# Tail of the gated feed-forward layer: order of the last down projections, and the scaling, residual add and store of the last two batches

A Trainium2 kernel in raw Bass, reviewed for correctness before it was run.

## The reference

~~~python
import numpy as np
import jax
import jax.numpy as jnp
def _softmax(x, axis=-1):
    return jax.nn.softmax(x, axis=axis)
def _gelu(x):
    return jax.nn.gelu(x, approximate=True)
def _silu(x):
    return jax.nn.silu(x)
def _sigmoid(x):
    return jax.nn.sigmoid(x)
def _layernorm(x, axis=-1, eps=1e-05):
    m = jnp.mean(x, axis=axis, keepdims=True)
    v = jnp.var(x, axis=axis, keepdims=True)
    return (x - m) / jnp.sqrt(v + eps)
def _scatter_add(tgt, idx, src, axis=0):
    return tgt.at[idx].add(src)
def _segment_sum(src, seg, n):
    return jax.ops.segment_sum(src, seg, n)
kernel_name = 'mk_seq_preln_d2_jaxref_r8_526a00'
def setup_inputs(seed: int=0):
    np.random.seed(seed)
    _w = jnp.asarray
    def _L0_attn_setup():
        import jax, jax.numpy as jnp
        import numpy as np
        B, S, HID = (1, 512, 256)
        NH, NKV, D = (16, 4, 128)
        QPG = NH // NKV
        GROUP = (QPG + 2) * D
        TOTAL = NKV * GROUP
        key = jax.random.key(seed)
        k0, k1, k2 = jax.random.split(key, 3)
        x = jax.random.normal(k0, (B, S, HID), dtype=jnp.float32)
        weight_qkv = jax.random.normal(k1, (TOTAL, HID), dtype=jnp.float32) * 0.02
        weight_proj = jax.random.normal(k2, (HID, NH * D), dtype=jnp.float32) * 0.02
        return {'x': x, 'weight_qkv': weight_qkv, 'weight_proj': weight_proj}
    _L0_attn_in = _L0_attn_setup()
    def _L0_ffn_setup():
        import jax, jax.numpy as jnp
        import numpy as np
        LN_EPS = 1e-05
        Q_EPS = 1e-05
        def ternary_quantize(w):
            scale = jnp.mean(jnp.abs(w))
            return jnp.clip(jnp.round(w / (scale + Q_EPS)), -1.0, 1.0)
        def layernorm(x, gamma, beta):
            mu = jnp.mean(x, axis=-1, keepdims=True)
            var = jnp.mean(jnp.square(x - mu), axis=-1, keepdims=True)
            return (x - mu) * jax.lax.rsqrt(var + LN_EPS) * gamma + beta
        key = jax.random.key(seed)
        k_x, k_w = jax.random.split(key)
        B, S, D_IN, D_OUT = (4, 256, 256, 256)
        x = jax.random.normal(k_x, (B, S, D_IN), dtype=jnp.float32)
        std = np.sqrt(2.0 / D_OUT).astype(np.float32)
        weight = jax.random.normal(k_w, (D_OUT, D_IN), dtype=jnp.float32) * std
        bias = jnp.zeros((D_OUT,), dtype=jnp.float32)
        ln_gamma = jnp.ones((D_IN,), dtype=jnp.float32)
        ln_beta = jnp.zeros((D_IN,), dtype=jnp.float32)
        return {'x': x, 'weight': weight, 'bias': bias, 'ln_gamma': ln_gamma, 'ln_beta': ln_beta}
    _L0_ffn_in = _L0_ffn_setup()
    def _L1_attn_setup():
        import jax, jax.numpy as jnp
        import numpy as np
        ROPE_THETA = 10000.0
        def rope(t, rot_dim):
            S = t.shape[-2]
            half = rot_dim // 2
            inv_freq = 1.0 / ROPE_THETA ** (jnp.arange(0, rot_dim, 2, dtype=jnp.float32) / rot_dim)
            freqs = jnp.arange(S, dtype=jnp.float32)[:, None] * inv_freq[None, :]
            freqs = jnp.repeat(freqs, 2, axis=-1)
            cos, sin = (jnp.cos(freqs), jnp.sin(freqs))
            t_rot, t_pass = (t[..., :rot_dim], t[..., rot_dim:])
            x = t_rot.reshape(*t_rot.shape[:-1], half, 2)
            rh = jnp.stack([-x[..., 1], x[..., 0]], axis=-1).reshape(t_rot.shape)
            t_rot = t_rot * cos + rh * sin
            return jnp.concatenate([t_rot, t_pass], axis=-1)
        def feature_map(x):
            norm = jnp.sqrt(jnp.sum(x * x, axis=-1, keepdims=True))
            return x / jnp.maximum(norm, 1e-12)
        key = jax.random.key(seed)
        kx, kwi, kwo = jax.random.split(key, 3)
        B, S, D = (8, 512, 256)
        scale = 0.02
        return {'X': jax.random.normal(kx, (B, S, D), dtype=jnp.float32), 'W_in': jax.random.normal(kwi, (3 * D, D), dtype=jnp.float32) * scale, 'b_in': jnp.zeros((3 * D,), dtype=jnp.float32), 'W_out': jax.random.normal(kwo, (D, D), dtype=jnp.float32) * scale, 'b_out': jnp.zeros((D,), dtype=jnp.float32)}
    _L1_attn_in = _L1_attn_setup()
    def _L1_ffn_setup():
        import jax, jax.numpy as jnp
        import numpy as np
        DIM = 256
        HID = 704
        ZERO_POINT = 128.0
        def _qlinear(x, wq, scale):
            W = (wq.astype(jnp.float32) - ZERO_POINT) * scale[:, None]
            return jnp.einsum('bsd,hd->bsh', x, W)
        key = jax.random.key(seed)
        ks = jax.random.split(key, 7)
        B, S = (4, 256)
        sg = jax.random.uniform(ks[1], (HID,)) * (0.02 / np.sqrt(DIM)) + 0.0001
        su = jax.random.uniform(ks[3], (HID,)) * (0.02 / np.sqrt(DIM)) + 0.0001
        sd = jax.random.uniform(ks[5], (DIM,)) * (0.02 / np.sqrt(HID)) + 0.0001
        return {'x': jax.random.normal(ks[0], (B, S, DIM), dtype=jnp.float32), 'wq_gate': jax.random.randint(ks[2], (HID, DIM), 0, 32, dtype=jnp.int32), 's_gate': sg, 'wq_up': jax.random.randint(ks[4], (HID, DIM), 0, 32, dtype=jnp.int32), 's_up': su, 'wq_down': jax.random.randint(ks[6], (DIM, HID), 0, 32, dtype=jnp.int32), 's_down': sd}
    _L1_ffn_in = _L1_ffn_setup()
    _d = {'L0_attn_x': _L0_attn_in['x'], 'L0_attn_weight_qkv': _L0_attn_in['weight_qkv'], 'L0_attn_weight_proj': _L0_attn_in['weight_proj'], 'L0_ffn_weight': _L0_ffn_in['weight'], 'L0_ffn_bias': _L0_ffn_in['bias'], 'L0_ffn_ln_gamma': _L0_ffn_in['ln_gamma'], 'L0_ffn_ln_beta': _L0_ffn_in['ln_beta'], 'L1_attn_W_in': _L1_attn_in['W_in'], 'L1_attn_b_in': _L1_attn_in['b_in'], 'L1_attn_W_out': _L1_attn_in['W_out'], 'L1_attn_b_out': _L1_attn_in['b_out'], 'L1_ffn_wq_gate': _L1_ffn_in['wq_gate'], 'L1_ffn_s_gate': _L1_ffn_in['s_gate'], 'L1_ffn_wq_up': _L1_ffn_in['wq_up'], 'L1_ffn_s_up': _L1_ffn_in['s_up'], 'L1_ffn_wq_down': _L1_ffn_in['wq_down'], 'L1_ffn_s_down': _L1_ffn_in['s_down']}
    _x0 = _d['L0_attn_x']
    _d['L0_attn_x'] = jax.random.normal(jax.random.fold_in(jax.random.key(seed), 1), (8, 256, 256), dtype=_x0.dtype)
    del _x0
    return _d
def reference(L0_attn_x, L0_attn_weight_qkv, L0_attn_weight_proj, L0_ffn_weight, L0_ffn_bias, L0_ffn_ln_gamma, L0_ffn_ln_beta, L1_attn_W_in, L1_attn_b_in, L1_attn_W_out, L1_attn_b_out, L1_ffn_wq_gate, L1_ffn_s_gate, L1_ffn_wq_up, L1_ffn_s_up, L1_ffn_wq_down, L1_ffn_s_down):
    def _L0_attn_ref(x, weight_qkv, weight_proj):
        import jax, jax.numpy as jnp
        import numpy as np
        B, S, HID = (1, 512, 256)
        NH, NKV, D = (16, 4, 128)
        QPG = NH // NKV
        GROUP = (QPG + 2) * D
        TOTAL = NKV * GROUP
        b, s, _ = x.shape
        qkv = jnp.einsum('bsh,ph->bsp', x, weight_qkv).reshape(b, s, NKV, GROUP)
        q = qkv[..., :QPG * D].reshape(b, s, NKV, QPG, D)
        k = qkv[..., QPG * D:(QPG + 1) * D]
        v = qkv[..., (QPG + 1) * D:]
        scale = 1.0 / jnp.sqrt(jnp.float32(D))
        scores = jnp.einsum('bsgqd,btgd->bgqst', q, k) * scale
        causal = jnp.tril(jnp.ones((s, s), dtype=bool))
        scores = jnp.where(causal, scores, jnp.finfo(scores.dtype).min)
        attn = jax.nn.softmax(scores, axis=-1)
        out = jnp.einsum('bgqst,btgd->bsgqd', attn, v)
        out = out.reshape(b, s, NH * D)
        return jnp.einsum('bse,he->bsh', out, weight_proj)
    def _L0_ffn_ref(x, weight, bias, ln_gamma, ln_beta):
        import jax, jax.numpy as jnp
        import numpy as np
        LN_EPS = 1e-05
        Q_EPS = 1e-05
        def ternary_quantize(w):
            scale = jnp.mean(jnp.abs(w))
            return jnp.clip(jnp.round(w / (scale + Q_EPS)), -1.0, 1.0)
        def layernorm(x, gamma, beta):
            mu = jnp.mean(x, axis=-1, keepdims=True)
            var = jnp.mean(jnp.square(x - mu), axis=-1, keepdims=True)
            return (x - mu) * jax.lax.rsqrt(var + LN_EPS) * gamma + beta
        xn = layernorm(x, ln_gamma, ln_beta)
        w_q = ternary_quantize(weight)
        return jnp.einsum('bsi,oi->bso', xn, w_q) + bias
    def _L1_attn_ref(X, W_in, b_in, W_out, b_out):
        import jax, jax.numpy as jnp
        import numpy as np
        ROPE_THETA = 10000.0
        def rope(t, rot_dim):
            S = t.shape[-2]
            half = rot_dim // 2
            inv_freq = 1.0 / ROPE_THETA ** (jnp.arange(0, rot_dim, 2, dtype=jnp.float32) / rot_dim)
            freqs = jnp.arange(S, dtype=jnp.float32)[:, None] * inv_freq[None, :]
            freqs = jnp.repeat(freqs, 2, axis=-1)
            cos, sin = (jnp.cos(freqs), jnp.sin(freqs))
            t_rot, t_pass = (t[..., :rot_dim], t[..., rot_dim:])
            x = t_rot.reshape(*t_rot.shape[:-1], half, 2)
            rh = jnp.stack([-x[..., 1], x[..., 0]], axis=-1).reshape(t_rot.shape)
            t_rot = t_rot * cos + rh * sin
            return jnp.concatenate([t_rot, t_pass], axis=-1)
        def feature_map(x):
            norm = jnp.sqrt(jnp.sum(x * x, axis=-1, keepdims=True))
            return x / jnp.maximum(norm, 1e-12)
        D = X.shape[-1]
        QKV = jnp.einsum('bsd,ed->bse', X, W_in) + b_in
        Q, K, V = jnp.split(QKV, 3, axis=-1)
        rot_dim = D // 2
        Q = rope(Q, rot_dim)
        K = rope(K, rot_dim)
        A = jnp.sum(feature_map(K) * V, axis=-2)
        Y = A[:, None, :] * Q
        Y = jnp.einsum('bsd,ed->bse', Y, W_out) + b_out
        return Y + X
    def _L1_ffn_ref(x, wq_gate, s_gate, wq_up, s_up, wq_down, s_down):
        import jax, jax.numpy as jnp
        import numpy as np
        DIM = 256
        HID = 704
        ZERO_POINT = 128.0
        def _qlinear(x, wq, scale):
            W = (wq.astype(jnp.float32) - ZERO_POINT) * scale[:, None]
            return jnp.einsum('bsd,hd->bsh', x, W)
        gate = _qlinear(x, wq_gate, s_gate)
        gate = jax.nn.silu(gate)
        up = _qlinear(x, wq_up, s_up)
        return _qlinear(gate * up, wq_down, s_down)
    x = L0_attn_x
    x = x + _L0_attn_ref(_layernorm(x, axis=-1), L0_attn_weight_qkv, L0_attn_weight_proj)
    x = x + _L0_ffn_ref(_layernorm(x, axis=-1), L0_ffn_weight, L0_ffn_bias, L0_ffn_ln_gamma, L0_ffn_ln_beta)
    x = x + _L1_attn_ref(_layernorm(x, axis=-1), L1_attn_W_in, L1_attn_b_in, L1_attn_W_out, L1_attn_b_out)
    x = x + _L1_ffn_ref(_layernorm(x, axis=-1), L1_ffn_wq_gate, L1_ffn_s_gate, L1_ffn_wq_up, L1_ffn_s_up, L1_ffn_wq_down, L1_ffn_s_down)
    return x
_drawn_inputs = setup_inputs
def setup_inputs(seed=0):
    import zlib
    import numpy as np
    out = dict(_drawn_inputs(seed))
    spreads = {'L0_ffn_bias': (0.0, 0.8),
     'L0_ffn_ln_gamma': (1.0, 0.2),
     'L0_ffn_ln_beta': (0.0, 0.1),
     'L1_attn_b_in': (0.0, 0.8),
     'L1_attn_b_out': (0.0, 2.0)}
    factors = {'L1_attn_W_in': 8.0,
     'L1_attn_W_out': 8.0,
     'L1_ffn_s_gate': 8.0,
     'L1_ffn_s_up': 8.0,
     'L1_ffn_s_down': 8.0}
    for name, (base, spread) in spreads.items():
        noise = np.random.default_rng([zlib.crc32(name.encode()), seed]).standard_normal(out[name].shape)
        drawn = base * np.exp(spread * noise) if base else spread * noise
        out[name] = jnp.asarray(drawn.astype(out[name].dtype))
    for name, factor in factors.items():
        out[name] = (out[name] * factor).astype(out[name].dtype)
    return out
~~~

## The kernel before

This version passed the check below.

Parts that the change does not touch are left out, as marked.

~~~python
from contextlib import ExitStack
import numpy as np
import concourse.bass as bass
from concourse import mybir
F32 = mybir.dt.float32
F32R = mybir.dt.float32r
I32 = mybir.dt.int32
ALU = mybir.AluOpType
ACT = mybir.ActivationFunctionType
AX = mybir.AxisListType
P = 128
NB = 8
S = 256
D = 256
KT = D // P
ST = S // P
NH = 16
NG = 4
DH = 128
J = NH // 2
HEADS_PER_GROUP = NH // NG
H = 64
SCALE = float(1.0 / np.sqrt(np.float32(DH)))
EPS = 1e-5
MASKED = -3.0e38
HID = 704
ZERO_POINT = 128.0
HT = -(-HID // P)
HLAST = HID - (HT - 1) * P
CH = 1024
NRAW = 7
PASSES = ((0, 0), (0, 1), (1, 0))
def build(nc, x_in, wk_in, wv_in, wq_in, wp_in, wt_in, gb_in, bias_in, bin_in, win_in, wout_in, wgu_in, sgu_in,
          wd_in, rope_in, out):
    with ExitStack() as ctx:
        def sb(name, shape, dt=F32):
            return ctx.enter_context(nc.sbuf_tensor(name, shape, dt))
        def sem(name):
            return ctx.enter_context(nc.semaphore(name))
# ... lines 40 to 103 left out
        XW = ST * (D + 1)
# ... lines 105 to 142 left out
        bank = [ctx.enter_context(nc.psum_tensor(f"bank{i}", [P, 512], F32)) for i in range(8)]
# ... lines 144 to 232 left out
        s_lkc = sem("k_cosine_products")
        s_lks = sem("k_sine_products")
        s_lr = sem("k_rope_done")
        s_lkb = sem("k_norm_bounded")
        s_lki = sem("k_inv_ready")
        s_lxs = sem("linear_xn_weighed")
        s_lG = sem("linear_token_sums_in_psum")
        s_lqe = sem("linear_q_copied")
        s_lqc = sem("q_rope_products")
        s_lqr = sem("q_rope_done")
        s_lst = sem("linear_ln_stats")
        s_lmo = sem("linear_ln_moments")
        s_lva = sem("linear_ln_variance_and_mean")
        s_lrd = sem("linear_ln_rstd")
        s_lrs = sem("linear_residual_scale")
        s_qbias = sem("q_bias_picked")
        s_guhi = sem("gate_up_weights_hi")
        s_lA = sem("A_ready")
        s_ly = sem("linear_yT_ready")
        s_lo = sem("linear_out_in_psum")
        s_la = sem("linear_added")
        s_gn = sem("gated_xn_ready")
        s_gT = sem("gated_xT_in_psum")
        s_ghi = sem("gated_xT_hi")
        s_glo = sem("gated_xT_lo")
        s_gg = sem("gate_in_psum")
        s_gu_ = sem("up_in_psum")
        s_gs = sem("gate_ready")
        s_gh = sem("hidden_ready")
        s_ghh = sem("hidden_hi")
        s_ghl = sem("hidden_lo")
        s_gd = sem("down_in_psum")
        s_gsc = sem("down_scaled")
        s_ga = sem("gated_added")
        s_gl = sem("gated_last_pair_added")
        s_zs = sem("last_gate_half_ready")
        s_zh = sem("last_hidden_half_ready")
        s_zhh = sem("last_hidden_half_hi")
        s_zhl = sem("last_hidden_half_lo")
        s_carrier = sem("wait_carrier")
        s_out = sem("out_stored")
        x_v = x_in.rearrange("b (t p) d -> b p t d", p=P)
        out_v = out.rearrange("b (t p) d -> b p t d", p=P)
        EARLY = ["k", ("q", 0)]
        LATE = ["v", ("q", 1), ("p", 0), ("q", 2), ("p", 1), ("q", 3), ("p", 2), ("p", 3)]
        CHUNKS = EARLY + LATE
        def chunk_parts(c):
            if c == "k":
                return wk_in, [big[:, a * CH:(a + 1) * CH] for a in range(2)]
            if c == "v":
                return wv_in, [big[:, (2 + a) * CH:(3 + a) * CH] for a in range(2)]
            if c[0] == "q":
                at = 4 + 2 * c[1]
                return wq_in[c[1]], [big[:, (at + a) * CH:(at + 1 + a) * CH] for a in range(2)]
            return wp_in[c[1]], [wp[:, c[1], a].rearrange("p h n -> p (h n)") for a in range(2)]
        def head_half(ap, half):
            return ap.rearrange("p (k n) -> p k n", k=KT)[:, :, half * 2 * DH:(half + 1) * 2 * DH]
        def piece(src, room, first, last, rows=P):
            return src[0:rows, first:last], [part[0:rows, first:last] for part in room], rows
        in_room = [big[:, a * 1024:(a + 1) * 1024] for a in range(2)]
        gu_room = [big[:, 3072 + a * 4 * HID:3072 + (a + 1) * 4 * HID] for a in range(2)]
        down_room = [down[:, a].rearrange("p i n -> p (i n)") for a in range(2)]
        LAYER_WEIGHTS = [
            piece(raw_in, in_room, 0, 2 * D), piece(raw_in[:, D:6 * D], in_room, 2 * D, 4 * D),
            piece(raw_gu, gu_room, 0, 2 * HID),
            piece(raw_gu, gu_room, 2 * HID, 4 * HID),
            piece(raw_d, down_room, 0, (HT - 1) * D), piece(raw_d, down_room, (HT - 1) * D, HT * D),
        ]
        IN0, IN1, GU0, GU1, DOWN0, DOWN1 = range(6)
        LANDED = {IN0: (0, 16), IN1: (0, 16), GU0: (2, 64), GU1: (2, 64), DOWN0: (3, 48), DOWN1: (3, 48)}
        INTS = (GU0, GU1, DOWN0, DOWN1)
# ... lines 304 to 325 left out
        def _(sp):
# ... lines 327 to 354 left out
            for half in range(2):
                sp.dma_start(wd[half * HLAST:(half + 1) * HLAST, HT - 1, :], wd_in[(HT - 1) * P:HID, :]).then_inc(s_rawl[3], 16)
            for b in range(NB - 2):
                sp.wait_ge(s_ga, b + 3)
                sp.dma_start(out_v[b], x[:, ST * b:ST * (b + 1), :]).then_inc(s_out, 16)
            for t in range(ST):
# ... lines 361 to 364 left out
        def _(pool):
# ... lines 366 to 377 left out
            def inv_std(call):
                wait_apart(pool, s_mo, call + 1)
                pool.tensor_scalar(variance[:, :], moments[:, :, 1], EPS, None, ALU.add).then_inc(s_var, 1)
                pool.wait_ge(s_var, call + 1)
                pool.tensor_tensor(rstd[:, :], variance[:, :], exponent[:, 0:ST], ALU.pow).then_inc(s_rs, 1)
# ... lines 383 to 402 left out
            def k_rotate(n):
# ... lines 404 to 407 left out
                pool.wait_ge(s_lsq, n + 1)
                pool.tensor_tensor(k, k_cos[q], k_sin[q], ALU.add).then_inc(s_lr, 1)
            def q_rotate(n):
                pool.wait_ge(s_lqc, n + 1)
                if n > 1:
                    pool.wait_ge(s_ly, 2 * n - 2)
                pool.tensor_tensor(q_sb[n % 2][:, 0, :].rearrange("p (t s) -> p t s", t=ST), q_cos, q_sin, ALU.add).then_inc(s_lqr, 1)
            def linear_scale(n):
                wait_apart(pool, s_lmo, n + 1)
                pool.tensor_scalar(l_variance[:, :], l_moments[:, :, 1], EPS, None, ALU.add).then_inc(s_lva, 1)
                pool.tensor_tensor(l_new[:, 0], l_moments[:, :, 0], minus_one[:, :], ALU.mult).then_inc(s_lva, 1)
                wait_apart(pool, s_lva, 2 * n + 2)
# ... lines 420 to 510 left out
                    ternary_bias(NB - 1)
                if n == 3:
                    linear_scale(NB - 2)
                if n == 4:
                    linear_scale(NB - 1)
                if n == 5:
                    pool.wait_ge(s_ln, NB - 1)
                    gated_weights_lo(GU1, 3)
                if n == NB - 2:
                    gated_inv_std()
            for n in range(NB):
                linear(n)
            q_rotate(NB - 1)
            def finish(b, q):
                xs = x[:, bass.ds(ST * b, ST), :]
                wait_apart(pool, s_gsc, b + 1)
                pool.tensor_tensor(xs, xs, scaled[q][:, :, :], ALU.add).then_inc(s_ga, 1)
            pool.sem_inc(s_ga, 2)
            def gated(m, first, last):
                if not last:
                    inv_std(NB + 2 * m + 1)
                if not first:
                    if not last:
                        wait_apart(pool, s_gn, 2 * m + 3)
                    for q in range(2):
                        finish(2 * m - 2 + q, q)
                if not last:
                    inv_std(NB + 2 * m + 2)
            gated(0, True, False)
            with pool.Fori(1, NB // 2 - 1) as m:
                gated(m, False, False)
            gated(NB // 2 - 1, False, True)
            b = NB - 2
            pool.wait_ge(s_gsc, b + 1)
            xs = x[:, ST * b:ST * (b + 1), :]
            pool.tensor_tensor(xs, xs, scaled[0][:, :, :], ALU.add).then_inc(s_ga, 1)
        def mm3(pe, out, lhs, rhs, first, last, passes=PASSES):
            for i, (a, b) in enumerate(passes):
                m = pe.matmul(out, lhs(a), rhs(b), start=first and i == 0, stop=last and i == len(passes) - 1,
                              skip_group_check=True)
            return m
        @block.tensor
        def _(pe):
            def transposes(out, src):
                for k in range(KT):
                    for t in range(ST):
                        m = pe.transpose(out[:, k * S + t * P:k * S + (t + 1) * P], src[:, t, k * P:(k + 1) * P], ident[:])
                return m
            def x_transpose(n):
                pe.wait_ge(s_xn, n + 1)
                if not (isinstance(n, int) and n == 0):
                    pe.wait_ge(*((s_ctc, 1) if isinstance(n, int) and n == 1 else (s_fa, n - 1)))
                transposes(x_bank(n), xn).then_inc(s_xTp, 1)
            def first_products(out, lhs, rhs, early_passes, late_passes, waits):
                for passes in (early_passes, late_passes):
                    if passes is late_passes:
                        pe.wait_ge(*waits)
                    for i in range(2):
                        for k in range(KT):
                            for p, (a, b) in enumerate(passes):
                                m = pe.matmul(out[:, i * S:(i + 1) * S], lhs(a, i, k), rhs(b, k),
                                              start=passes is early_passes and i + k + p == 0,
                                              stop=passes is late_passes and i + k == KT, skip_group_check=True)
                return m
            def first_k():
                pe.wait_ge(s_xhi, 1)
                pe.wait_ge(s_wsplit, 1)
                first_products(bM, lambda a, i, k: wk[:, a, k, i * DH:(i + 1) * DH], lambda a, k: xT[:, a, k, :],
                               ((0, 0), (1, 0)), ((0, 1),), (s_xlo, 1)).then_inc(s_kp, 1)
            def first_q():
                pe.wait_ge(s_whi, 3)
                first_products(bQ, lambda a, i, k: wq[:, 0, a, k, i * DH:(i + 1) * DH], lambda a, k: xT[:, a, k, :],
                               ((0, 0), (0, 1)), ((1, 0),), (s_wsplit, 3)).then_inc(s_qp, 1)
            def k_project(n, half):
                if half == 0:
                    pe.wait_ge(s_xlo, n + 1)
                else:
                    pe.wait_ge(s_klo, 2 * n + 1)
                for i in range(2):
                    g = 2 * half + i
                    for k in range(KT):
                        m = mm3(pe, bM[:, i * S:(i + 1) * S], lambda a: wk[:, a, k, g * DH:(g + 1) * DH],
# ... lines 593 to 846 left out
            def gate_and_up(m, i, weight_parts):
# ... lines 848 to 861 left out
                for g, (bank_of, done) in enumerate(((bG, s_gg), (bU, s_gu_))):
# ... lines 863 to 867 left out
                    mm.then_inc(done, 1)
            def down_project(m, i, weight_parts, half=None):
                u = HT * m + i
                if half is None:
                    pe.wait_ge(s_ghl, u + 1)
                elif i == HT - 1:
                    pe.wait_ge(s_zhl, half + 1)
                elif half == 0:
                    pe.wait_ge(s_ghl, u + 1)
# ... lines 877 to 882 left out
                for b in range(2) if half is None else (half,):
                    if i == 0 and not (isinstance(m, int) and m == 0):
                        pe.wait_ge(s_gsc, 2 * m - 1 + b)
                    for t in range(ST):
                        at = b * S + t * P
                        if i == HT - 1:
                            mm = mm3(pe, bD[b][:, t * D:(t + 1) * D], lambda a: hT[i % 3][:, 0, at:at + P],
                                     lambda a: down[:, a, i, :], False, True, ((0, 0), (0, 1))[:weight_parts])
                        else:
                            mm = mm3(pe, bD[b][:, t * D:(t + 1) * D], lambda a: hT[i % 3][:, a, at:at + P],
                                     lambda a: down[:, a, i, :], i == 0 and t == 0, False,
                                     PASSES if weight_parts == 2 else PASSES[::2])
                    if i == HT - 1:
                        mm.then_inc(s_gd, 1)
            def gated(m, first, last, weight_parts):
                for i in range(HT):
# ... lines 899 to 911 left out
            pe.wait_ge(s_const, 4)
            keep_busy(15)
            for t in range(ST):
                pe.wait_ge(s_xn0, t + 1)
                for k in range(KT):
                    m = pe.transpose(bY[:, k * S + t * P:k * S + (t + 1) * P], xn[:, t, k * P:(k + 1) * P], ident[:])
            m.then_inc(s_xTp, 1)
            keep_busy(8)
            first_k()
            first_q()
            pe.wait_ge(s_wsplit, 4)
            k_project(0, 1)
            scores(0, 0)
            q_project(0, 1)
            weights(0, late=1)
            v_project(0, 0)
            scores(0, 1)
            weights(0, late=2)
            q_project(0, 2)
            batch(0, False)
            with pe.Fori(1, NB - 1) as n:
                batch(n, False)
            batch(NB - 1, True)
            for n in range(1, NB):
                linear(n)
            def rest(weight_parts):
                gate_and_up(0, 0, weight_parts)
                gate_and_up(0, 1, weight_parts)
                linear_out(NB - 1)
                gated(0, True, False, weight_parts)
                with pe.Fori(1, NB // 2 - 1) as m:
                    gated(m, False, False, weight_parts)
                gated(NB // 2 - 1, False, True, weight_parts)
                for half in range(2):
                    for i in (HT - 2, HT - 1):
                        down_project(NB // 2 - 1, i, weight_parts, half)
            pe.wait_ge(s_flag, 1)
            flag = pe.value_load(lo_flag[0:1, 0:1])
            with pe.If(flag == 0):
                rest(1)
            with pe.Else():
                rest(2)
        @block.scalar
        def _(act):
            def hi(out, src, waits, done):
                act.wait_ge(*waits)
                act.activation(out, src, ACT.Copy).then_inc(done, 1)
            def early(i, half):
                n = CHUNKS.index(EARLY[i])
                act.wait_ge(s_raw[n], 16)
                act.activation(head_half(chunk_parts(EARLY[i])[1][0], half), head_half(raw[:, n % NRAW, :], half),
                               ACT.Copy).then_inc(s_whi, 1)
            def late_hi(i):
                n = CHUNKS.index(LATE[i])
                act.wait_ge(s_raw[n], 16)
                act.activation(chunk_parts(LATE[i])[1][0], raw[:, n % NRAW, :], ACT.Copy).then_inc(s_wph, 1)
            def x_hi(n):
                hi(xT[:, 0].rearrange("p k s -> p (k s)"), x_bank(n)[:, :], (s_xTp, n + 1), s_xhi)
            def k_hi(n, half):
                hi(kT[:, 0, 2 * half:2 * half + 2].rearrange("p g s -> p (g s)"), bM[:, :], (s_kp, 2 * n + half + 1), s_khi)
            def v_hi(n, t):
                hi(v[:, 0, t], bM[:, :], (s_vp, 2 * n + t + 1), s_vhi)
            def q_hi(n, j):
                hi(qT[:, 0].rearrange("p h s -> p (h s)"), bQ[:, :], (s_qp, J * n + j + 1), s_qhi)
            def pT_hi(n, j):
                t = J * n + j
                hi(pT0[:, 0], bT0[:, :], (s_pTp, 2 * t + 1), s_pThi)
                hi(pT1[:, 0], bT1[:, 0:2 * P], (s_pTp, 2 * t + 2), s_pThi)
# ... lines 980 to 990 left out
            def normalise_first():
                act.wait_ge(s_ri, 1)
                for r, (a, b) in enumerate(((0, P), (P, 3 * P))):
                    m = act.activation(prob[:, 0, 1, a:b], prob[:, 0, 1, a:b], ACT.Copy, scale=rowinv[:, 0, 2 + r:3 + r])
                m.then_inc(s_pn1, 1)
            def batch(n, last):
# ... lines 997 to 1067 left out
            def late_layer_hi(n):
                src, (high, _), _ = LAYER_WEIGHTS[n]
                act.wait_ge(s_rawl[LANDED[n][0]], LANDED[n][1])
                if n in (DOWN0, DOWN1):
                    act.activation(high, src.bitcast(I32), ACT.Copy, bias=-ZERO_POINT).then_inc(s_lwhi, 1)
                elif n in (IN0, IN1):
                    for some, hi in zip(by_pairs(src), by_halves(high)):
                        m = act.activation(hi, some, ACT.Copy)
                    m.then_inc(s_lwhi, 1)
                else:
                    act.activation(high, src, ACT.Copy).then_inc(s_lwhi, 1)
            def gated_weights_hi(n, half):
                src, (high, _), _ = LAYER_WEIGHTS[n]
                at = slice(half * HID, (half + 1) * HID)
                act.wait_ge(s_qp, J * (NB - 1) + 2)
                act.wait_ge(s_zero, 2 * INTS.index(n) + half + 1)
                m = act.activation(high[:, at], src[:, at], ACT.Copy)
                if half:
# ... lines 1086 to 1092 left out
            def sum_down_lo(part):
                at = slice(3 * D * part, 3 * D * (part + 1))
                act.wait_ge(s_dwlo, part + 1)
                sum_lo(2 + part, raw_d[:, at], down_room[1][:, at])
            def subtract_zero_point(n, half):
                src = LAYER_WEIGHTS[n][0][:, half * HID:(half + 1) * HID]
                act.wait_ge(s_rawl[LANDED[n][0]], LANDED[n][1])
                act.activation(src, src.bitcast(I32), ACT.Copy, bias=-ZERO_POINT).then_inc(s_zero, 1)
            def ternary_hi(n):
                act.wait_ge(s_fT, n + 1)
# ... lines 1103 to 1107 left out
                act.wait_ge(s_fz, n + 1)
                act.activation(zT[:, 0].rearrange("p k s -> p (k s)"), z, ACT.Copy).then_inc(s_fhi, 1)
            def linear_x_hi(n, q):
                hi(xTs[q][:, 0].rearrange("p k s -> p (k s)"), bM[:, :], (s_lT, n + 1), s_lhi)
            def gated_x_hi(b, m=0, q=None):
                q = b if q is None else q
                act.wait_ge(s_gT, b + 1)
                act.activation(xT4[:, m, 0, :, q * S:(q + 1) * S], bM[:, :].rearrange("p (k s) -> p k s", k=KT),
                               ACT.Copy).then_inc(s_ghi, 1)
            def linear_residual(n):
                act.wait_ge(s_lrs, n + 2)
# ... lines 1119 to 1124 left out
            def order_wv():
                act.wait_ge(s_rawl[0], 16)
                act.activation(wv_pairs.rearrange("p k (e i) -> p k e i", e=2),
                               raw_v[:, :, 0:P].rearrange("p k (i e) -> p k e i", e=2), ACT.Copy).then_inc(s_wvo, 1)
            def linear_wv():
                act.wait_ge(s_wvp, 1)
                act.activation(wv_bias[:, :, 0:D], bM[:, :].rearrange("p (e c) -> p e c", e=2), ACT.Copy).then_inc(s_wv, 1)
            def k_bias():
                for some, out in zip(by_pairs(b_in[:, D:2 * D]), by_halves(b_k)):
# ... lines 1134 to 1144 left out
            def constants():
                act.wait_ge(s_ctp, 1)
                act.activation(rope[:, :, :, 1, :], bM[:, :].rearrange("p (f t s) -> p f t s", f=2, t=ST), ACT.Copy).then_inc(s_ctc, 1)
            def k_squares(n):
                act.wait_ge(s_lke, n + 1)
# ... lines 1150 to 1160 left out
            def linear_q(n):
                act.wait_ge(s_qTp, n + 1)
                if n == 0:
                    act.wait_ge(s_qbias, 1)
                act.activation(q_sb[n % 2][:, 1, :], bQ[:, S:2 * S], ACT.Identity, bias=q_bias[:, 1:2]).then_inc(s_lqe, 1)
            def linear_y(n):
                act.wait_ge(s_lqr, n + 1)
                if n > 0:
                    act.wait_ge(s_lo, n)
                for e in range(2):
                    act.wait_ge(s_lA, 2 * n + e + 1)
                    act.activation(yT[:, e, :], q_sb[n % 2][:, e, :], ACT.Copy, scale=A_sb[:, e:e + 1]).then_inc(s_ly, 1)
            def linear(n):
                if n > 1:
# ... lines 1175 to 1206 left out
            def hidden_hi(m, i):
                rows = tile_rows(i)[1]
                act.wait_ge(s_gh, HT * m + i + 1)
                act.activation(hT[i % 3][rows, 0], hidden[i % 2][rows, :], ACT.Copy).then_inc(s_ghh, 1)
            def last_tile():
                u = HT * (NB // 2) - 1
# ... lines 1213 to 1219 left out
                for b in range(2):
                    of = slice(b * S, (b + 1) * S)
                    act.wait_ge(s_zh, b + 1)
                    act.activation(hT[(HT - 1) % 3][low, 0, of], hidden[(HT - 1) % 2][low, of], ACT.Copy).then_inc(s_zhh, 1)
            def gated(m, first, last):
                for i in range(HT):
# ... lines 1226 to 1236 left out
            early(1, 1)
            k_hi(0, 0)
            late_hi(0)
            q_hi(0, 0)
            late_hi(1)
            late_hi(2)
            k_hi(0, 1)
            q_hi(0, 1)
            exps(0, 0)
            v_hi(0, 0)
            normalise_first()
            late_hi(3)
            q_hi(0, 2)
            pT_hi(0, 0)
            exps(0, 1)
            batch(0, False)
            act.wait_ge(s_tab, 16 * 6)
            with act.Fori(1, NB - 1) as n:
                batch(n, False)
            batch(NB - 1, True)
            weigh(0)
            k_squares(1)
            for n in range(1, NB):
                linear(n)
            gated_silu(0, 0)
            linear_y(NB - 1)
            linear_residual(NB - 1)
            hidden_hi(0, 0)
            gated(0, True, False)
            with act.Fori(1, NB // 2 - 1) as m:
                gated(m, False, False)
            gated(NB // 2 - 1, False, True)
            b = NB - 2
            act.wait_ge(s_ga, b + 3)
            act.dma_start(out_v[b], x[:, ST * b:ST * (b + 1), :]).then_inc(s_out, 16)
        @block.vector
        def _(dve):
            def x_tile(b, t):
                return x[:, bass.ds(ST * b + t, 1), :].rearrange("p o d -> p (o d)")
            def ln_moments(call, b):
                for t in range(ST):
                    m = dve.bn_stats(stats[:, t, :], x_tile(b, t))
                m.then_inc(s_st, 1)
                wait_apart(dve, s_st, call + 1)
                for t in range(ST):
                    m = dve.bn_aggr(moments[:, t, :], stats[:, t, :])
                m.then_inc(s_mo, 1)
            def ln_apply(call, b):
                dve.wait_ge(s_mo, call + 1)
                dve.wait_ge(s_rs, call + 1)
                for t in range(ST):
                    m = dve.tensor_scalar(xn[:, t, :], x_tile(b, t), moments[:, t, 0:1], rstd[:, t:t + 1],
                                          ALU.subtract, ALU.mult)
                return m
            def lo(out, src, hi, waits, done):
                dve.wait_ge(*waits)
                dve.tensor_tensor(out, src, f32(hi), ALU.subtract).then_inc(done, 1)
            def early(i, half):
                n = CHUNKS.index(EARLY[i])
                hi, low = chunk_parts(EARLY[i])[1]
                dve.wait_ge(s_raw[n], 16)
                lo(head_half(low, half), head_half(raw[:, n % NRAW, :], half), head_half(hi, half), (s_whi, 2 * i + half + 1),
                   s_wsplit)
            def x_apply(n):
                if not (isinstance(n, int) and n == 0):
                    dve.wait_ge(s_xTp, n)
                ln_apply(n, n).then_inc(s_xn, 1)
            def x_lo(n):
                lo(xT[:, 1].rearrange("p k s -> p (k s)"), x_bank(n)[:, :], xT[:, 0].rearrange("p k s -> p (k s)"),
                   (s_xhi, n + 1), s_xlo)
            def k_lo(n, half):
                part = [kT[:, a, 2 * half:2 * half + 2].rearrange("p g s -> p (g s)") for a in range(2)]
                lo(part[1], bM[:, :], part[0], (s_khi, 2 * n + half + 1), s_klo)
            def v_lo(n, t):
                lo(v[:, 1, t], bM[:, :], v[:, 0, t], (s_vhi, 2 * n + t + 1), s_vlo)
            def q_lo(n, j):
                part = [qT[:, a].rearrange("p h s -> p (h s)") for a in range(2)]
                lo(part[1], bQ[:, :], part[0], (s_qhi, J * n + j + 1), s_qlo)
            def pT_lo(n, j, part):
                pT, src = ((pT0, bT0[:, :]), (pT1, bT1[:, 0:2 * P]))[part]
# ... lines 1317 to 1322 left out
            def row_max_first(n, j):
# ... lines 1324 to 1326 left out
                diagonal = mask[:, P:2 * P].rearrange("p (o n) -> p o n", o=1).to_broadcast([P, 2, P])
                dve.tensor_tensor(prob[:, j % 2, :, 0:P], halves[:, :, 0], diagonal, ALU.add).then_inc(s_sc, 1)
            def row_max_rest(n, j):
                t = J * n + j
# ... lines 1331 to 1357 left out
            def add_y(n):
                dve.wait_ge(s_yp, n + 1)
                xs = x[:, bass.ds(ST * n, ST), :].rearrange("p t d -> p (t d)")
                dve.tensor_tensor(xs, bY[:, :], xs, ALU.add).then_inc(s_ya, 1)
            def batch(n, last):
                for j in range(J):
# ... lines 1364 to 1441 left out
            def ternary_weights(part):
                if part == 0:
                    dve.wait_ge(s_absp, 1)
                    dve.tensor_scalar(scale_eps[:, :], bM[:, 0:1], 1.0 / (D * D), EPS, ALU.mult, ALU.add).then_inc(s_half, 1)
                    dve.wait_ge(s_half, 1)
                    dve.tensor_scalar(half_scale[:, 0:1], scale_eps[:, :], 0.5, None, ALU.mult)
# ... lines 1448 to 1479 left out
            def ternary_moments(n):
# ... lines 1481 to 1488 left out
                dve.wait_ge(s_fmo, n + 1)
                dve.tensor_scalar(t_variance[:, :], t_moments[:, :, 1], 1.0 + EPS, EPS * EPS, ALU.mult, ALU.add).then_inc(s_fvar, 1)
            def ternary_apply(n):
                dve.wait_ge(s_frs, n + 1)
# ... lines 1493 to 1498 left out
            def add_bank(n, out_bank, out_ready, residual_ready, done):
                dve.wait_ge(out_ready, n + 1)
                dve.wait_ge(residual_ready, n + 1)
                xs = x[:, bass.ds(ST * n, ST), :].rearrange("p t d -> p (t d)")
                dve.tensor_tensor(xs, out_bank[:, :], xs, ALU.add).then_inc(done, 1)
            def linear_add(n):
                dve.wait_ge(s_lo, n + 1)
                dve.tensor_tensor(x[:, ST * n:ST * (n + 1), :], bY[:, :].rearrange("p (t d) -> p t d", t=ST),
                                  biases[:, 1:2, :].to_broadcast([P, ST, D]), ALU.add).then_inc(s_la, 1)
            def linear_apply(n):
                dve.wait_ge(s_lrs, n + 2)
# ... lines 1510 to 1522 left out
            def k_copy(n):
# ... lines 1524 to 1526 left out
                dve.tensor_tensor(k_sb[n % 2], bK[n % 2][:, :].rearrange("p (t d) -> p t d", t=ST),
                                  b_k.rearrange("p (o d) -> p o d", o=1).to_broadcast([P, ST, D]), ALU.add).then_inc(s_lke, 1)
            def k_cosine(n):
                q = n % 2
# ... lines 1531 to 1556 left out
            def linear(n):
# ... lines 1558 to 1589 left out
                if n == NB - 1:
                    dve.wait_ge(s_lop, 1)
                    dve.tensor_reduce(lo_sum[:, :], bO[:, 8:12], AX.X, ALU.add).then_inc(s_lor, 1)
                    dve.wait_ge(s_lor, 1)
                    dve.tensor_scalar(lo_flag[:, :], lo_sum[:, :], 0.0, None, ALU.is_gt).then_inc(s_flag, 1)
            def down_weights_lo(first, last, landed):
                dve.wait_ge(s_lwhi, landed + 1)
                dve.scalar_tensor_tensor(down_room[1][:, first:last], raw_d[:, first:last].bitcast(I32), -ZERO_POINT,
                                         f32(down_room[0][:, first:last]), ALU.add, ALU.subtract).then_inc(s_dwlo, 1)
            def gated_moments():
                for t in range(ST):
# ... lines 1601 to 1606 left out
                dve.wait_ge(s_fmo, NB + 1)
                dve.tensor_scalar(t_variance[:, :], t_moments[:, :, 1], 1.0, EPS, ALU.mult, ALU.add).then_inc(s_fvar, 1)
            def gated_apply(b):
                if isinstance(b, int) and b == 0:
# ... lines 1611 to 1640 left out
            def hidden_lo(m, i):
# ... lines 1642 to 1645 left out
                else:
                    rows = slice(HLAST, 2 * HLAST)
                    dve.tensor_tensor(room[0:HLAST, 0], hidden[i % 2][rows, :], f32(room[rows, 0]), ALU.subtract).then_inc(s_ghl, 1)
            def scale_down(b, q):
                dve.wait_ge(s_gd, b + 1)
                dve.wait_ge(s_ga, b + 1)
                for t in range(ST):
                    m = dve.tensor_tensor(scaled[q][:, t, :], bD[q][:, t * D:(t + 1) * D], biases[:, 2, :], ALU.mult)
                m.then_inc(s_gsc, 1)
            def last_tile():
                u = HT * (NB // 2) - 1
# ... lines 1657 to 1706 left out
            dve.wait_ge(s_mo, 1)
            dve.tensor_scalar(variance[:, :], moments[:, :, 1], 1.0, EPS, ALU.mult, ALU.add).then_inc(s_var, 1)
            dve.wait_ge(s_rs, 1)
            for t in range(ST):
# ... lines 1711 to 1728 left out
            q_lo(0, 2)
            pT_lo(0, 0, 0)
            pT_lo(0, 0, 1)
            row_max_first(0, 2)
            invert_sums(0, 1)
            normalise(0, 1)
            batch(0, False)
            dve.wait_ge(s_tab, 16 * 6)
            for b in range(2, NB):
                dve.wait_ge(s_x[b], 16)
            with dve.Fori(1, NB - 1) as n:
                batch(n, False)
            batch(NB - 1, True)
            k_copy(1)
            linear_apply(2)
            add_y(NB - 1)
            for n in range(1, NB):
                linear(n)
            gated_x_lo(1)
            linear_sum(NB - 1)
            q_products(NB - 1)
            linear_add(NB - 2)
            dve.wait_ge(s_gn, 2)
            ln_moments(NB + 1, 2)
            hidden_tile(0, 0)
            hidden_tile(0, 1)
            gated_apply(2)
            hidden_lo(0, 0)
            linear_add(NB - 1)
            gated(0, True, False)
            with dve.Fori(1, NB // 2 - 1) as m:
                gated(m, False, False)
            gated(NB // 2 - 1, False, True)
            scale_down(NB - 2, 0)
            b = NB - 1
            dve.wait_ge(s_gd, b + 1)
            dve.wait_ge(s_ga, b + 1)
            for t in range(ST):
                dve.tensor_tensor(bD[1][:, t * D:(t + 1) * D], bD[1][:, t * D:(t + 1) * D], biases[:, 2, :], ALU.mult).then_inc(s_gsc, 1)
            for t in range(ST):
                dve.wait_ge(s_gsc, b + t + 1)
                dve.tensor_tensor(x_tile(b, t), bD[1][:, t * D:(t + 1) * D], x_tile(b, t), ALU.add).then_inc(s_gl, 1)
def kernel(**inputs):
    import concourse.bacc as bacc
    from concourse.bass_utils import run_bass_kernel_spmd
    def tiles(w):
        return w.reshape(-1, P, w.shape[1]).transpose(1, 0, 2)
    def rows(*vectors):
        return np.ascontiguousarray(np.stack([np.broadcast_to(r, (P, r.shape[-1])) for r in vectors], 1))
    w = {k: np.asarray(a) for k, a in inputs.items()}
    qkv = w["L0_attn_weight_qkv"].reshape(NG, HEADS_PER_GROUP + 2, DH, D)
    proj = w["L0_attn_weight_proj"].T.reshape(4, 4, DH, D)
    last = {k: w[k].T for k in ("L1_ffn_wq_gate", "L1_ffn_wq_up", "L1_ffn_wq_down")}
    inv_freq = np.float32(1.0) / np.float32(10000.0) ** (np.arange(0, P, 2, dtype=np.float32) / np.float32(P))
    angle = np.repeat(np.arange(S, dtype=np.float32)[:, None] * inv_freq[None, :], 2, axis=1).reshape(ST, P, P)
    sign = np.where(np.arange(P) % 2 == 0, np.float32(-1.0), np.float32(1.0))
    rope = np.stack([np.cos(angle), np.sin(angle) * sign]).astype(np.float32)
    hid = np.zeros((2, HT * P), np.float32)
    hid[0, :HID], hid[1, :HID] = w["L1_ffn_s_gate"], w["L1_ffn_s_up"]
    arrays = {
        "x": w["L0_attn_x"],
        "wk": tiles(qkv[:, HEADS_PER_GROUP].reshape(NG * DH, D).T),
        "wv": tiles(qkv[:, HEADS_PER_GROUP + 1].reshape(NG * DH, D).T),
        "wq": np.stack([tiles(qkv[g, :HEADS_PER_GROUP].reshape(-1, D).T) for g in range(NG)]),
        "wp": proj.transpose(0, 2, 1, 3),
        "wt": tiles(w["L0_ffn_weight"].T),
        "gamma_beta": np.stack([w["L0_ffn_ln_gamma"].reshape(KT, P), w["L0_ffn_ln_beta"].reshape(KT, P)]).transpose(2, 0, 1),
        "biases": rows(w["L0_ffn_bias"], w["L1_attn_b_out"], w["L1_ffn_s_down"]),
        "b_in": rows(w["L1_attn_b_in"]),
        "w_in": tiles(w["L1_attn_W_in"].T),
# ... lines 1799 to 1807 left out
    for name, a in arrays.items():
# ... lines 1809 to 1813 left out
        aps.append(nc.dram_tensor("in_" + name, a.shape, mybir.dt.from_np(a.dtype), kind="ExternalInput").ap())
    out = nc.dram_tensor("out", (NB, S, D), F32, kind="ExternalOutput").ap()
# ... lines 1816 to 1818 left out
~~~

## The change

The change shortens the end of the kernel, where only the last pair of batches is left. The tensor engine runs hidden tile `HT - 2` for both halves before tile `HT - 1`, so that it has work while the last hidden tile is being split. Batch 6 is shared out: the vector engine scales its first 128 tokens, the scalar engine copies the other 128 out of PSUM, and Pool scales that copy and does both residual adds. This frees the vector engine sooner for batch 7, which it still scales and adds itself.

~~~diff
--- before.py
+++ after.py
@@ -262,8 +262,10 @@
         s_ghh = sem("hidden_hi")
         s_ghl = sem("hidden_lo")
         s_gd = sem("down_in_psum")
         s_gsc = sem("down_scaled")
+        s_gcopy = sem("second_tokens_of_batch_6_copied")
+        s_gmul = sem("second_tokens_of_batch_6_scaled")
         s_ga = sem("gated_added")
         s_gl = sem("gated_last_pair_added")
         s_zs = sem("last_gate_half_ready")
         s_zh = sem("last_hidden_half_ready")
@@ -540,11 +542,15 @@
             with pool.Fori(1, NB // 2 - 1) as m:
                 gated(m, False, False)
             gated(NB // 2 - 1, False, True)
             b = NB - 2
+            first, second = (x[:, ST * b + t, :] for t in range(ST))
             pool.wait_ge(s_gsc, b + 1)
-            xs = x[:, ST * b:ST * (b + 1), :]
-            pool.tensor_tensor(xs, xs, scaled[0][:, :, :], ALU.add).then_inc(s_ga, 1)
+            pool.tensor_tensor(first, first, scaled[0][:, 0, :], ALU.add)
+            pool.wait_ge(s_gcopy, 1)
+            pool.tensor_tensor(scaled[1][:, 1, :], scaled[1][:, 1, :], biases[:, 2, :], ALU.mult).then_inc(s_gmul, 1)
+            pool.wait_ge(s_gmul, 1)
+            pool.tensor_tensor(second, second, scaled[1][:, 1, :], ALU.add).then_inc(s_ga, 1)
         def mm3(pe, out, lhs, rhs, first, last, passes=PASSES):
             for i, (a, b) in enumerate(passes):
                 m = pe.matmul(out, lhs(a), rhs(b), start=first and i == 0, stop=last and i == len(passes) - 1,
                               skip_group_check=True)
@@ -941,10 +947,10 @@
                 gated(0, True, False, weight_parts)
                 with pe.Fori(1, NB // 2 - 1) as m:
                     gated(m, False, False, weight_parts)
                 gated(NB // 2 - 1, False, True, weight_parts)
-                for half in range(2):
-                    for i in (HT - 2, HT - 1):
+                for i in (HT - 2, HT - 1):
+                    for half in range(2):
                         down_project(NB // 2 - 1, i, weight_parts, half)
             pe.wait_ge(s_flag, 1)
             flag = pe.value_load(lo_flag[0:1, 0:1])
             with pe.If(flag == 0):
@@ -1266,8 +1272,11 @@
             with act.Fori(1, NB // 2 - 1) as m:
                 gated(m, False, False)
             gated(NB // 2 - 1, False, True)
             b = NB - 2
+            act.wait_ge(s_gd, b + 1)
+            act.wait_ge(s_ga, b + 2)
+            act.activation(scaled[1][:, 1, :], bQ[:, D:2 * D], ACT.Copy).then_inc(s_gcopy, 1)
             act.wait_ge(s_ga, b + 3)
             act.dma_start(out_v[b], x[:, ST * b:ST * (b + 1), :]).then_inc(s_out, 16)
         @block.vector
         def _(dve):
@@ -1758,9 +1767,11 @@
             gated(0, True, False)
             with dve.Fori(1, NB // 2 - 1) as m:
                 gated(m, False, False)
             gated(NB // 2 - 1, False, True)
-            scale_down(NB - 2, 0)
+            dve.wait_ge(s_gd, NB - 1)
+            dve.wait_ge(s_ga, NB - 1)
+            dve.tensor_tensor(scaled[0][:, 0, :], bD[0][:, 0:D], biases[:, 2, :], ALU.mult).then_inc(s_gsc, 1)
             b = NB - 1
             dve.wait_ge(s_gd, b + 1)
             dve.wait_ge(s_ga, b + 1)
             for t in range(ST):
~~~

## The check

The check is the build for the chip, then a run in the instruction-level simulator with its race detector on. The run must end, and the outputs must be finite and agree with the reference within bounds. The ways it can end:

A. it passes
B. a data race: two accesses to the same memory (SBUF, PSUM or DRAM) that nothing orders, a PSUM bank conflict among them
C. a semaphore race: a wait that different increments can meet, or an increment or clear that is not ordered with a wait and can change what the wait sees
D. deadlock or hang: instructions wait on each other for ever, whether the build finds the cycle, the simulator stops, or the run times out
E. NaN or inf turns up in an output or on the way
F. wrong values: finite, but they differ from the reference by more than the check allows
G. a read of memory that was never written or still holds another tile's data, or an access out of bounds
H. the build refuses the kernel: no space, an operand or instruction that the hardware rules do not allow, or a check of the builder such as low-precision accumulation
I. the chip stops the program with an error

## The review, before the run

**Down projection order.** Only the loop nest is swapped. For `i = 4`, half 0 waits for `s_ghl` at `u + 1` and half 1 follows it on the same engine. For `i = 5`, each half waits for `s_zhl` at `half + 1`. The halves write different banks, `bD[0]` and `bD[1]`, and `start` is set only at `i == 0 and t == 0`, so interleaving clears no partial sum. `s_gd` still reaches 7 after half 0 and 8 after half 1. Safe.

**s_ga and s_gsc counts.** Pool starts `s_ga` at 2 and `finish` adds one for each of batches 0 to 5, giving 8. The final add gives 9, which the store awaits (`b + 3` with b = 6). `s_gsc` is 6 after batch 5, 7 after the new vector multiply, then 8 and 9 from batch 7. Pool's wait is for 7 and the vector engine's waits are for 8 and 9. Each semaphore has one incrementing engine. Safe.

**scaled[0].** The vector engine writes token tile 0 after `s_ga >= 7`, so `finish(4, 0)` has read the buffer. Pool reads it after `s_gsc >= 7`. Safe.

**scaled[1].** The scalar engine writes token tile 1 after `s_ga >= 8`, so `finish(5, 1)` is done, and with it the vector write that it consumed. Pool multiplies after `s_gcopy` and adds after `s_gmul`. Batch 7 is scaled in place in `bD[1]` and never uses `scaled[1]`. Safe.

**x and the store.** Pool's first add carries no increment, but the second add follows it in order on the same queue and signals `s_ga`. This is a small risk only.

**biases on Pool.** The load is ordered through the scalar engine's `s_tab` wait and then `s_gcopy`. Safe.

**Deadlock.** The chain is PE `s_gd`, scalar `s_gcopy`, Pool `s_gmul` and `s_ga`, then the store. The scalar and vector engines both finish `last_tile` before these waits. No cycle appears.

**Numerics.** Copy then multiply in fp32 is the same arithmetic as before.

**Bank identity.** The scalar engine reads `bQ[:, D:2 * D]`, while `down_project` leaves batch 6 in `bD[0]`. The definitions are not shown, so the copy is right only if `bQ` is `bD[0]`. With eight banks for all phases that alias is likely; otherwise the values are wrong.

**Least trusted: the bank of batch 6.** If `bQ` is `bD[0]`, two engines read one bank. The vector engine waits for `s_gd >= 7` and `s_ga >= 7`, then reads `bD[0][:, 0:D]`. The scalar engine waits for `s_gd >= 7` and `s_ga >= 8`, then reads `bQ[:, D:2 * D]`.

The bank holds 512 fp32 columns, so columns 0 to 255 and 256 to 511 are the same bank on all 128 partitions. Neither engine waits for the other. `s_gcopy` goes to Pool alone, and the `s_gsc` increment is not awaited by the scalar engine. Both are released by the same matmul, so the reads are likely to overlap.

The Trainium skill's PSUM page says that two engines on one bank and quadrant collide even when both only read and the columns are disjoint. Before the change, `scale_down(NB - 2, 0)` read both tiles on the vector engine, so the case could not arise.

Elsewhere the code keeps such reads apart. `lo` waits for the matching `hi`. `linear_y` reads the scalar engine's copy of `bQ` with only `s_lqr` to order it, which suggests that the vector products wait for `s_lqe`. The cure would be a vector wait on `s_gcopy`, or a scalar wait on `s_gsc >= 7`.

The remaining doubt is whether the detector counts read against read.

A 36%, B 50%, C 2%, D 2%, E 1%, F 5%, G 2%, H 1%, I 1%

Forecast: B

## The result

The version failed with a data race.

~~~text
PsumBankConflict: PSUM bank conflict (core 0): DVE READ(bank1) and the earlier Activation READ(bank1) both use PSUM bank 1, partitions 0-31, and nothing orders them: the earlier instruction is Activation instruction #759 and engine DVE is only synchronized with Activation instructions through #758. Two engines may not access one 2048-byte PSUM bank within the same 32-partition quadrant at the same time, reads included and whether or not their bytes overlap (here partitions 0-127 on Activation and 0-127 on DVE): the bank is one single-ported RAM per partition and the hardware does not arbitrate. On trn2 the NEFF runs to completion and NRT reports TRAINIUM_NC_ERROR_TYPE_PSUM_COLLISION (NRT_EXEC_COMPLETED_WITH_ERR, code 1004), a colliding read can return corrupted data and a colliding Activation or DVE write is mostly dropped; measured for every pairing of a PE write, an Activation read or write and a DVE read or write in one block, clean across quadrants and across banks. Order the two with a semaphore wait, or put them on different banks. (neuron-cc's scheduler fences such pairs, in a pass concourse does not run; Tile serializes the accesses to each PSUM bank.)
Prior Instruction I-4586 : ACT Activation wait:S[gated_added]>=8 out=[dt.float32@qkv_set+256:[[3072, 128], [1, 256]]] in=[dt.float32@bank1_set+256:[[512, 128], [1, 256]], 0, 1, 0] func=ActivationFunctionType.Copy  update:S[second_tokens_of_batch_6_copied]++1
Current Instruction I-5956 : DVE TensorTensor wait:S[gated_added]>=7 out=[dt.float32@y_set:[[512, 128], [1, 256]]] in=[dt.float32@bank1_set:[[512, 128], [1, 256]], dt.float32@biases_set+512:[[768, 128], [1, 256]]] op=AluOpType.mult  update:S[down_scaled]++1
~~~

## The repair

A later version passed the same check. Against the failing version:

~~~diff
--- before.py
+++ after.py
@@ -883,26 +883,31 @@
                 if i == 0:
                     if isinstance(m, int) and m == 0:
                         pe.wait_ge(s_dwlo, 2)
                         pe.wait_ge(s_lqe, NB)
                         pe.wait_ge(s_lqc, NB)
                         pe.wait_ge(s_flag, 1)
                 for b in range(2) if half is None else (half,):
                     if i == 0 and not (isinstance(m, int) and m == 0):
                         pe.wait_ge(s_gsc, 2 * m - 1 + b)
+                        if isinstance(m, int) and m == NB // 2 - 1 and b == 0:
+                            pe.wait_ge(s_glo, NB)
                     for t in range(ST):
                         at = b * S + t * P
+                        room, alone = bD[b][:, t * D:(t + 1) * D], t == 0
+                        if isinstance(m, int) and m == NB // 2 - 1 and b == 0 and t == 1:
+                            room, alone = bM[:, 0:D], True
                         if i == HT - 1:
-                            mm = mm3(pe, bD[b][:, t * D:(t + 1) * D], lambda a: hT[i % 3][:, 0, at:at + P],
+                            mm = mm3(pe, room, lambda a: hT[i % 3][:, 0, at:at + P],
                                      lambda a: down[:, a, i, :], False, True, ((0, 0), (0, 1))[:weight_parts])
                         else:
-                            mm = mm3(pe, bD[b][:, t * D:(t + 1) * D], lambda a: hT[i % 3][:, a, at:at + P],
-                                     lambda a: down[:, a, i, :], i == 0 and t == 0, False,
+                            mm = mm3(pe, room, lambda a: hT[i % 3][:, a, at:at + P],
+                                     lambda a: down[:, a, i, :], i == 0 and alone, False,
                                      PASSES if weight_parts == 2 else PASSES[::2])
                     if i == HT - 1:
                         mm.then_inc(s_gd, 1)
             def gated(m, first, last, weight_parts):
                 for i in range(HT):
                     if last and i == HT - 1:
                         last_gate_and_up(weight_parts)
                     elif not (first and i < 2):
                         gate_and_up(m, i, weight_parts)
@@ -1269,19 +1274,19 @@
             linear_residual(NB - 1)
             hidden_hi(0, 0)
             gated(0, True, False)
             with act.Fori(1, NB // 2 - 1) as m:
                 gated(m, False, False)
             gated(NB // 2 - 1, False, True)
             b = NB - 2
             act.wait_ge(s_gd, b + 1)
             act.wait_ge(s_ga, b + 2)
-            act.activation(scaled[1][:, 1, :], bQ[:, D:2 * D], ACT.Copy).then_inc(s_gcopy, 1)
+            act.activation(scaled[1][:, 1, :], bM[:, 0:D], ACT.Copy).then_inc(s_gcopy, 1)
             act.wait_ge(s_ga, b + 3)
             act.dma_start(out_v[b], x[:, ST * b:ST * (b + 1), :]).then_inc(s_out, 16)
         @block.vector
         def _(dve):
             def x_tile(b, t):
                 return x[:, bass.ds(ST * b + t, 1), :].rearrange("p o d -> p (o d)")
             def ln_moments(call, b):
                 for t in range(ST):
                     m = dve.bn_stats(stats[:, t, :], x_tile(b, t))
~~~

## Which parts matter

Each of these was run through the same check:

- only the part of the repair at lines 892 to 899 (from `for t in range(ST):`) of the failing version: failed with a data race, as before
- only the part of the repair at lines 1278 to 1278 (from `act.activation(scaled[1][:, 1, :], bQ[:, D:2 * D], ACT.Copy).then_inc(`) of the failing version: gave wrong values ("output 0 (8, 256, 256): relative error 4.271e-02 (under 2e-2 is asked for); farthest at (6, 132, 210): -23.985565185546875 for 5.363597869873047")

## Why

The conflict is between two lines that the change added. On the scalar engine, `act.activation(scaled[1][:, 1, :], bQ[:, D:2 * D], ACT.Copy)` reads the second half of a PSUM bank. On the vector engine, `dve.tensor_tensor(scaled[0][:, 0, :], bD[0][:, 0:D], biases[:, 2, :], ALU.mult)` reads the first half of one. The message names them `bank1_set+256` and `bank1_set`, so `bQ` and `bD[0]` are the same bank. It is 512 fp32 columns wide, and D is 256.

With b = 6, the scalar engine waits for `s_gd >= 7` and `s_ga >= 8`. The vector engine waits for `s_gd >= 7` and `s_ga >= 7`. The last matmul of half 0 raises `s_gd` to 7. Pool starts `s_ga` at 2 and adds one for each of batches 0 to 5, which gives 8. Those events release both engines, and neither waits for the other.

`s_gcopy` is awaited by Pool alone. The vector engine's increment of `s_gsc` to 7 is not awaited by the scalar engine. The scalar engine's later wait for `s_ga >= 9` comes after its copy and orders only the store. That is the tool's statement: the copy is Activation #759, and the vector engine is synchronized only through #758. The columns are disjoint and both accesses are reads, but the rule is per bank and quadrant.

Before the change, `scale_down(NB - 2, 0)` read both token tiles on the vector engine, so no second reader existed.

The repair gives the scalar engine a bank of its own. For the last pair, half 0 and t = 1, the tensor engine writes `room, alone = bM[:, 0:D], True`, and the copy reads `bM[:, 0:D]`. The vector engine keeps `bD[0]`. The two reads then have no bank in common, so this is a cure.

The runs of parts show that both pieces are needed. With the matmul part alone, the copy still reads bank 1 and the race remains. With the copy line alone, the race is gone, but the copy picks up old contents of `bM`. The values are wrong, farthest at (6, 132, 210), a token of batch 6 in the second tile. That part only silences the race.

Two further lines follow from the new bank. `alone` makes the first matmul into `bM` carry `start`, because the `start` given at t = 0 clears bits in `bD[0]` only. `pe.wait_ge(s_glo, NB)` names the condition for using `bM`: the last transposed input there has been split. Neither was removed by itself (not run), and the line numbers do not settle whether the wait was in the first partial run.

The swapped loop over `i` and `half`, Pool's split add and `s_gmul` have nothing to do with the fault. The repair leaves them as they were.

A smaller repair would keep bank 1 and order the reads: `act.wait_ge(s_gsc, b + 1)` before the copy, or a vector wait on `s_gcopy` before its multiply (not run). It would give up the overlap of the two reads.

## On a chip

Yes, it could do harm whenever the two reads overlap in time, which is likely because both wait for the same matmul, though nothing here was run on a chip. The Trainium skill's PSUM page reports that a ScalarE read with a VectorE read of one bank and quadrant, disjoint columns included, raises `PSUM_COLLISION` with status 1004, and that colliding reads mostly return wrong data.

## The review in hindsight

The review was right. The deciding step was to compare the two engines' waits and find "Neither engine waits for the other", after noting that columns 0 to 255 and 256 to 511 lie in one bank. It had to assume that `bQ` is `bD[0]`, since the definitions are left out, and it marked that as a condition. The message confirms it as bank 1.

One supporting sentence is not borne out by the printed code: "`linear_y` reads the scalar engine's copy of `bQ` with only `s_lqr` to order it, which suggests that the vector products wait for `s_lqe`." `linear_y` also waits for `s_lo` and `s_lA`, and the vector products are left out, so nothing printed shows that wait. The conclusion did not rest on it.

The remaining doubt, "whether the detector counts read against read", took 36% to a pass. The page that the review cited already counts such reads as a collision.

## What to carry to other kernels

When the evacuation of a PSUM tile is split between the scalar and vector engines, check the bank and not the columns: two reads of disjoint column halves can still collide unless something orders them. Resolve buffer names to banks first, because two names can be one bank. If the cure moves a result to another bank, move the producer and the reader together. Check how the new bank's written-bits get cleared (here by `start` on the first matmul there, which would also clear the bits of a group still open in that bank), and that this matmul waits for the bank's earlier readers and writers.
